# First attention phase: K-low operand zero-padded to all 128 partitions, and the separate residual/scratch buffer folded into the normalised-input and gate-input buffers

A Trainium2 kernel in raw Bass, reviewed for correctness before it was run.

## The reference

~~~python
import numpy as np
import jax
import jax.numpy as jnp
def _softmax(x, axis=-1):
    return jax.nn.softmax(x, axis=axis)
def _gelu(x):
    return jax.nn.gelu(x, approximate=True)
def _silu(x):
    return jax.nn.silu(x)
def _sigmoid(x):
    return jax.nn.sigmoid(x)
def _layernorm(x, axis=-1, eps=1e-05):
    m = jnp.mean(x, axis=axis, keepdims=True)
    v = jnp.var(x, axis=axis, keepdims=True)
    return (x - m) / jnp.sqrt(v + eps)
def _scatter_add(tgt, idx, src, axis=0):
    return tgt.at[idx].add(src)
def _segment_sum(src, seg, n):
    return jax.ops.segment_sum(src, seg, n)
kernel_name = 'mk_hybrid_d1_jaxref_r4_891d67'
def setup_inputs(seed: int=0):
    np.random.seed(seed)
    _w = jnp.asarray
    def _L0_attn_a_setup():
        import jax, jax.numpy as jnp
        import numpy as np
        from math import log2, floor
        HEADS = 16
        DIM_HEAD = 64
        SCALE = DIM_HEAD ** (-0.5)
        def _get_slopes(heads):
            def pow2_slopes(n):
                start = 2 ** (-2 ** (-(log2(n) - 3)))
                return [start * start ** i for i in range(n)]
            if log2(heads).is_integer():
                return pow2_slopes(heads)
            c = 2 ** floor(log2(heads))
            return pow2_slopes(c) + pow2_slopes(2 * c)[0::2][:heads - c]
        key = jax.random.key(seed)
        k1, k2, k3 = jax.random.split(key, 3)
        b, n, dim = (2, 512, 256)
        inner = HEADS * DIM_HEAD
        x = jax.random.normal(k1, (b, n, dim), dtype=jnp.float32)
        w_qkv = jax.random.normal(k2, (dim, 3 * inner), dtype=jnp.float32) * dim ** (-0.5)
        w_out = jax.random.normal(k3, (inner, dim), dtype=jnp.float32) * inner ** (-0.5)
        b_out = jnp.zeros((dim,), dtype=jnp.float32)
        return {'x': x, 'w_qkv': w_qkv, 'w_out': w_out, 'b_out': b_out}
    _L0_attn_a_in = _L0_attn_a_setup()
    def _L0_attn_b_setup():
        import jax, jax.numpy as jnp
        import numpy as np
        INF_APPROX = 1e+30
        ROTARY_BASE = 10000.0
        D_HEAD = 128
        def _rope(x, base=ROTARY_BASE):
            _, length, _, width = x.shape
            half = width // 2
            positions = jnp.arange(length, dtype=x.dtype)
            dims = jnp.arange(half, dtype=x.dtype)
            ang_freqs = jnp.power(base, -dims / half)
            radians = positions[:, None] * ang_freqs[None, :]
            cos = jnp.cos(radians)[None, :, None, :]
            sin = jnp.sin(radians)[None, :, None, :]
            even, odd = jnp.split(x, 2, axis=-1)
            return jnp.concatenate([even * cos - odd * sin, even * sin + odd * cos], axis=-1)
        key = jax.random.key(seed)
        k1, k2, k3, k4, k5 = jax.random.split(key, 5)
        B, T, M, H, D = (2, 1024, 256, 8, 128)
        n_layer = 24
        x = jax.random.normal(k1, (B, T, M), dtype=jnp.float32)
        std_qkv = M ** (-0.5)
        std_o = (M * 2 * n_layer) ** (-0.5)
        w_aq = jnp.zeros((M, H, D), dtype=jnp.float32)
        w_ak = std_qkv * jax.random.normal(k3, (M, H, D), dtype=jnp.float32)
        w_av = std_qkv * jax.random.normal(k4, (M, H, D), dtype=jnp.float32)
        w_ao = std_o * jax.random.normal(k5, (H, D, M), dtype=jnp.float32)
        return {'x': x, 'w_aq': w_aq, 'w_ak': w_ak, 'w_av': w_av, 'w_ao': w_ao}
    _L0_attn_b_in = _L0_attn_b_setup()
    def _L0_ffn_setup():
        import jax, jax.numpy as jnp
        import numpy as np
        B, S, D = (2, 256, 256)
        E, K, I = (8, 2, 256)
        LIMIT = 7.0
        ALPHA = 1.702
        def _swiglu(t, limit):
            glu = jnp.minimum(t[..., ::2], limit)
            lin = jnp.clip(t[..., 1::2], -limit, limit)
            return glu * jax.nn.sigmoid(ALPHA * glu) * (lin + 1.0)
        key = jax.random.key(seed)
        k0, k1, k2, k3 = jax.random.split(key, 4)
        return {'x': jax.random.normal(k0, (B, S, D), jnp.float32), 'norm_w': jnp.ones((D,), jnp.float32), 'gate_w': jax.random.normal(k1, (E, D), jnp.float32) / np.sqrt(D).astype(np.float32), 'gate_b': jnp.zeros((E,), jnp.float32), 'mlp1_w': jax.random.normal(k2, (E, 2 * I, D), jnp.float32) / np.sqrt(D).astype(np.float32), 'mlp1_b': jnp.zeros((E, 2 * I), jnp.float32), 'mlp2_w': jax.random.normal(k3, (E, D, I), jnp.float32) / np.sqrt(I).astype(np.float32), 'mlp2_b': jnp.zeros((E, D), jnp.float32)}
    _L0_ffn_in = _L0_ffn_setup()
    _d = {'L0_attn_a_x': _L0_attn_a_in['x'], 'L0_attn_a_w_qkv': _L0_attn_a_in['w_qkv'], 'L0_attn_a_w_out': _L0_attn_a_in['w_out'], 'L0_attn_a_b_out': _L0_attn_a_in['b_out'], 'L0_attn_b_w_aq': _L0_attn_b_in['w_aq'], 'L0_attn_b_w_ak': _L0_attn_b_in['w_ak'], 'L0_attn_b_w_av': _L0_attn_b_in['w_av'], 'L0_attn_b_w_ao': _L0_attn_b_in['w_ao'], 'L0_ffn_norm_w': _L0_ffn_in['norm_w'], 'L0_ffn_gate_w': _L0_ffn_in['gate_w'], 'L0_ffn_gate_b': _L0_ffn_in['gate_b'], 'L0_ffn_mlp1_w': _L0_ffn_in['mlp1_w'], 'L0_ffn_mlp1_b': _L0_ffn_in['mlp1_b'], 'L0_ffn_mlp2_w': _L0_ffn_in['mlp2_w'], 'L0_ffn_mlp2_b': _L0_ffn_in['mlp2_b']}
    _x0 = _d['L0_attn_a_x']
    _d['L0_attn_a_x'] = jax.random.normal(jax.random.fold_in(jax.random.key(seed), 1), (8, 512, 256), dtype=_x0.dtype)
    del _x0
    return _d
def reference(L0_attn_a_x, L0_attn_a_w_qkv, L0_attn_a_w_out, L0_attn_a_b_out, L0_attn_b_w_aq, L0_attn_b_w_ak, L0_attn_b_w_av, L0_attn_b_w_ao, L0_ffn_norm_w, L0_ffn_gate_w, L0_ffn_gate_b, L0_ffn_mlp1_w, L0_ffn_mlp1_b, L0_ffn_mlp2_w, L0_ffn_mlp2_b):
    def _L0_attn_a_ref(x, w_qkv, w_out, b_out):
        import jax, jax.numpy as jnp
        import numpy as np
        from math import log2, floor
        HEADS = 16
        DIM_HEAD = 64
        SCALE = DIM_HEAD ** (-0.5)
        def _get_slopes(heads):
            def pow2_slopes(n):
                start = 2 ** (-2 ** (-(log2(n) - 3)))
                return [start * start ** i for i in range(n)]
            if log2(heads).is_integer():
                return pow2_slopes(heads)
            c = 2 ** floor(log2(heads))
            return pow2_slopes(c) + pow2_slopes(2 * c)[0::2][:heads - c]
        b, n, _ = x.shape
        qkv = x @ w_qkv
        q, k, v = jnp.split(qkv, 3, axis=-1)
        def to_heads(t):
            return t.reshape(b, n, HEADS, DIM_HEAD).transpose(0, 2, 1, 3)
        q, k, v = map(to_heads, (q, k, v))
        q = q * SCALE
        sim = jnp.einsum('bhid,bhjd->bhij', q, k)
        slopes = jnp.asarray(_get_slopes(HEADS), dtype=sim.dtype)[:, None, None]
        i = jnp.arange(n)
        rel = -jnp.abs(i[None, :] - i[:, None]).astype(sim.dtype)
        sim = sim + rel[None, :, :] * slopes
        causal = jnp.triu(jnp.ones((n, n), dtype=bool), 1)
        mask_value = -jnp.finfo(sim.dtype).max
        sim = jnp.where(causal, mask_value, sim)
        attn = jax.nn.softmax(sim, axis=-1)
        out = jnp.einsum('bhij,bhjd->bhid', attn, v)
        out = out.transpose(0, 2, 1, 3).reshape(b, n, HEADS * DIM_HEAD)
        return out @ w_out + b_out
    def _L0_attn_b_ref(x, w_aq, w_ak, w_av, w_ao):
        import jax, jax.numpy as jnp
        import numpy as np
        INF_APPROX = 1e+30
        ROTARY_BASE = 10000.0
        D_HEAD = 128
        def _rope(x, base=ROTARY_BASE):
            _, length, _, width = x.shape
            half = width // 2
            positions = jnp.arange(length, dtype=x.dtype)
            dims = jnp.arange(half, dtype=x.dtype)
            ang_freqs = jnp.power(base, -dims / half)
            radians = positions[:, None] * ang_freqs[None, :]
            cos = jnp.cos(radians)[None, :, None, :]
            sin = jnp.sin(radians)[None, :, None, :]
            even, odd = jnp.split(x, 2, axis=-1)
            return jnp.concatenate([even * cos - odd * sin, even * sin + odd * cos], axis=-1)
        B, T, M = x.shape
        q = jnp.einsum('btm,mhd->bthd', x, w_aq)
        k = jnp.einsum('btm,mhd->bthd', x, w_ak)
        v = jnp.einsum('btm,mhd->bthd', x, w_av)
        q = _rope(q)
        k = _rope(k)
        s = jnp.einsum('bihd,bjhd->bhij', q, k) / D_HEAD
        i = jnp.arange(T)[:, None]
        j = jnp.arange(T)[None, :]
        mask = (i < j).astype(x.dtype)[None, None, :, :]
        s = s - jnp.asarray(INF_APPROX, x.dtype) * mask
        p = jax.nn.softmax(s, axis=-1)
        o = jnp.einsum('bhij,bjhd->bihd', p, v)
        r = jnp.einsum('bihd,hdm->bim', o, w_ao)
        return r
    def _L0_ffn_ref(x, norm_w, gate_w, gate_b, mlp1_w, mlp1_b, mlp2_w, mlp2_b):
        import jax, jax.numpy as jnp
        import numpy as np
        B, S, D = (2, 256, 256)
        E, K, I = (8, 2, 256)
        LIMIT = 7.0
        ALPHA = 1.702
        def _swiglu(t, limit):
            glu = jnp.minimum(t[..., ::2], limit)
            lin = jnp.clip(t[..., 1::2], -limit, limit)
            return glu * jax.nn.sigmoid(ALPHA * glu) * (lin + 1.0)
        eps = jnp.finfo(x.dtype).eps
        h = x * jax.lax.rsqrt(jnp.mean(x * x, axis=-1, keepdims=True) + eps) * norm_w
        flat = h.reshape(-1, D)
        logits = flat @ gate_w.T + gate_b
        vals, idx = jax.lax.top_k(logits, K)
        wts = jax.nn.softmax(vals, axis=-1)
        t1 = jnp.einsum('td,efd->tef', flat, mlp1_w) + mlp1_b
        act = _swiglu(t1, LIMIT)
        y = jnp.einsum('tei,edi->ted', act, mlp2_w) + mlp2_b
        sel = jnp.take_along_axis(y, idx[:, :, None], axis=1)
        out = jnp.sum(sel * wts[:, :, None], axis=1).reshape(x.shape)
        return x + out
    x = L0_attn_a_x
    x = x + _L0_attn_a_ref(_layernorm(x, axis=-1), L0_attn_a_w_qkv, L0_attn_a_w_out, L0_attn_a_b_out)
    x = x + _L0_ffn_ref(_layernorm(x, axis=-1), L0_ffn_norm_w, L0_ffn_gate_w, L0_ffn_gate_b, L0_ffn_mlp1_w, L0_ffn_mlp1_b, L0_ffn_mlp2_w, L0_ffn_mlp2_b)
    x = x + _L0_attn_b_ref(_layernorm(x, axis=-1), L0_attn_b_w_aq, L0_attn_b_w_ak, L0_attn_b_w_av, L0_attn_b_w_ao)
    x = x + _L0_ffn_ref(_layernorm(x, axis=-1), L0_ffn_norm_w, L0_ffn_gate_w, L0_ffn_gate_b, L0_ffn_mlp1_w, L0_ffn_mlp1_b, L0_ffn_mlp2_w, L0_ffn_mlp2_b)
    return x
_drawn_inputs = setup_inputs
def setup_inputs(seed=0):
    import zlib
    import numpy as np
    out = dict(_drawn_inputs(seed))
    spreads = {'L0_attn_a_b_out': (0.0, 0.1),
     'L0_attn_b_w_aq': (0.0, 0.8),
     'L0_ffn_norm_w': (1.0, 0.2),
     'L0_ffn_gate_b': (0.0, 0.1),
     'L0_ffn_mlp1_b': (0.0, 0.1),
     'L0_ffn_mlp2_b': (0.0, 0.1)}
    factors = {'L0_attn_b_w_ak': 8.0}
    for name, (base, spread) in spreads.items():
        noise = np.random.default_rng([zlib.crc32(name.encode()), seed]).standard_normal(out[name].shape)
        drawn = base * np.exp(spread * noise) if base else spread * noise
        out[name] = jnp.asarray(drawn.astype(out[name].dtype))
    for name, factor in factors.items():
        out[name] = (out[name] * factor).astype(out[name].dtype)
    return out
~~~

## The kernel before

This version passed the check below.

Parts that the change does not touch are left out, as marked.

~~~python
from contextlib import ExitStack
from math import log2
import numpy as np
import concourse.bass as bass
from concourse import mybir
F32 = mybir.dt.float32
F32R = mybir.dt.float32r
I32 = mybir.dt.int32
U32 = mybir.dt.uint32
ALU = mybir.AluOpType
ACT = mybir.ActivationFunctionType
AX = mybir.AxisListType.X
NB, N, D = 8, 512, 256
TT = N // 128
NT = NB * TT
NU = NB * 8
E, HID = 8, 256
NS = 2 * NT + E - 1
NSP = 72
WIDE = 1280
OFF = [0, 128, 384, 768]
PTO = [0, 512, 1024, 896]
PARTS = ((0,), (1, 3), (2,))
LIMIT, ALPHA = 7.0, 1.702
EPS = float(np.finfo(np.float32).eps)
C_ID, C_IOTA, C_TRI, C_P, C_TOK, C_I8 = 0, 128, 256, 384, 385, 417
C_PAD = 432
C_N = 432 + NSP
PLACES = 2 * NT * 128
SPLIT = [(c, kc) for c in (0, 2, 4, 1, 3, 5) for kc in range(2)]
SPLIT_AT = {c: 2 * i + 2 for i, c in enumerate((0, 2, 4, 1, 3, 5))}
STAGED = [16 * (2 if i < 4 else 1) + (96 if i < 2 else 0) for i in range(8)]
def program(nc, T):
    ctx = ExitStack()
    def sem(name):
        return ctx.enter_context(nc.semaphore(name))
    def dram(name, shape):
        return nc.dram_tensor(name, shape, F32).ap()
    with ctx:
        def sb(name, shape, dt=F32, c=ctx):
            return c.enter_context(nc.sbuf_tensor(name, shape, dt))
        bank = [ctx.enter_context(nc.psum_tensor(f"bank{i}", [128, 512], F32)) for i in range(8)]
# ... lines 43 to 67 left out
        WO = sb("WO", [128, 8, D])
# ... lines 69 to 89 left out
                self.a_o, self.a_ss, self.a_hT, self.a_ev = (sem(n + s) for n in ("a_o", "a_ss", "a_hT", "a_ev"))
                self.v_xT, self.v_mx, self.v_nm, self.v_rc = (sem(n + s) for n in ("v_xT", "v_mx", "v_nm", "v_rc"))
                self.v_sc, self.v_x1 = sem("v_sc" + s), sem("v_x1" + s)
                self.v_st = [sem("v_st0" + s), sem("v_st1" + s)]
                self.v_xn, self.v_xl, self.v_h, self.v_lg = (sem(n + s) for n in ("v_xn", "v_xl", "v_h", "v_lg"))
                self.v_top, self.v_w = sem("v_top" + s), sem("v_w" + s)
                self.p_rs = [sem("p_rs0" + s), sem("p_rs1" + s)]
                self.p_r2, self.p_xs = sem("p_r2" + s), sem("p_xs" + s)
                self.d_x = [sem(f"d_x{i}{s}") for i in range(nx)]
                self.d_h, self.d_r = sem("d_h" + s), sem("d_r" + s)
        def gate_buffers(b):
            return (b("st", [128, 2, TT, 6]), b("mv", [128, 2, TT, 2]), b("ve", [128, 2, TT]),
                    b("rstd", [128, 2, TT]), b("xs", [128, TT, D]), b("hh", [128, TT, D]), b("ss", [128, TT]),
                    b("r2", [128, TT]), b("lg", [128, TT, E]), b("v8", [128, TT, E]), b("i8", [128, TT, E], U32),
                    b("if8", [128, TT, E]), b("dv", [128, TT]))
        def top_two(e, q, piece, bt, lg, v8, i8, if8, dv):
            g0 = bt * TT
            if piece == 0:
                e.wait_ge(q.m_lg, bt + 1)
                if bt:
                    e.wait_ge(q.v_w, 3 * bt)
                e.tensor_tensor(lg[:], bank[7][:, 0:TT * E].rearrange("p (t k) -> p t k", k=E),
                                gb[:].rearrange("p (a k) -> p a k", a=1).broadcast_to([128, TT, E]),
                                ALU.add).then_inc(q.v_lg, 1)
            elif piece == 1:
                e.wait_ge(q.v_lg, bt + 1)
                for t in range(TT):
                    e.max(v8[:, t], lg[:, t]).then_inc(q.v_top, 1)
            elif piece == 2:
                e.wait_ge(q.v_top, 11 * bt + 4)
                for t in range(TT):
                    e.max_index(i8[:, t], v8[:, t], lg[:, t]).then_inc(q.v_top, 1)
            elif piece == 3:
                e.wait_ge(q.v_top, 11 * bt + 8)
                e.tensor_copy(if8[:], i8[:]).then_inc(q.v_top, 1)
                e.tensor_tensor(dv[:], v8[:, :, 1], v8[:, :, 0], ALU.subtract).then_inc(q.v_top, 1)
                io = cst[:, C_I8:C_I8 + E].rearrange("p (a k) -> p a k", a=1).broadcast_to([128, TT, E])
                e.wait_ge(q.v_top, 11 * bt + 9)
# ... lines 128 to 130 left out
            else:
                e.wait_ge(q.a_ev, bt + 1)
                e.tensor_scalar(w1[:, g0:g0 + TT], dv[:], 1.0, None, ALU.add).then_inc(q.v_w, 1)
                e.wait_ge(q.v_w, 3 * bt + 1)
                e.reciprocal(w1[:, g0:g0 + TT], w1[:, g0:g0 + TT]).then_inc(q.v_w, 1)
                e.wait_ge(q.v_w, 3 * bt + 2)
                e.tensor_tensor(w2[:, g0:g0 + TT], w1[:, g0:g0 + TT], dv[:], ALU.mult).then_inc(q.v_w, 1)
        def attention_a():
            c = ExitStack()
            def b(name, shape, dt=F32):
                return sb(f"{name}_0", shape, dt, c)
            q = Phase("", 2)
            v_q, v_v, p_kd, p_xb = sem("v_q"), sem("v_v"), sem("p_kd"), sem("p_xb")
            d_tab = [sem(f"d_tab{i}") for i in range(4)]
            with c:
                tab = b("tab", [128, 16, 512])
                X = b("X", [128, 2, TT, D])
                xn = b("xn", [128, TT, D])
                xTh = b("xTh", [128, 2, 512], F32R)
                xTl = b("xTl", [128, 2, 512], F32R)
                QS, KS = (b(f"q{i}", [128, 2, 2, 512], F32R) for i in range(2))
                KL = b("q2", [128, 2, 512], F32R)
                V = b("V", [128, 2, TT, 512])
                P = b("P", [128, 3, WIDE])
                PT = b("PT", [128, 2, WIDE])
                OT = b("OT", [128, 8, 512])
                mx, nm, rs, rc = (b(n, [128, 3, 4]) for n in ("mx", "nm", "rs", "rc"))
                sts, mvs, ves, rstds, xs, hh, ss, r2, lg, v8, i8, if8, dv = gate_buffers(b)
                hT = stage
                def turned(bt, kc):
                    return 2 * bt + kc + 1
                def halves(u, j):
                    return 4 * u + 2 * j + 2
                def tensor(e):
                    def turn4(src, kc, out):
                        for t in range(TT):
                            i = e.transpose(bank[7][:, t * 128:(t + 1) * 128], src[:, t, kc * 128:(kc + 1) * 128], ident)
                        i.then_inc(out, 1)
                    def xpose(bt, kc):
                        e.wait_ge(q.v_xn, 4 * bt + 4)
# ... lines 171 to 177 left out
                    def proj_qk(u, j):
# ... lines 179 to 187 left out
                        if s >= 2 and j and (s - 1) % 4 > 1:
                            e.wait_ge(v_v, 4 * ((s - 1) // 4 + 1) + 2 * ((s - 1) % 4 - 2) + 2)
                        elif s >= 2 and not j and s % 4 > 1 and g < 16:
                            e.wait_ge(v_v, 4 * g + 2 * (s % 4 - 2) + 1)
                        elif u == 0:
                            e.wait_ge(v_v, 3 + j)
                        else:
                            e.wait_ge(v_q, halves(u - 1, j))
                        o = bank[j][:]
                        for kc in range(2):
# ... lines 198 to 202 left out
                    def proj_v(g, t):
# ... lines 204 to 210 left out
                        if g == 0 and t > 1:
                            e.wait_ge(v_v, t - 1)
                        elif g:
                            u = 4 * g - 2 + t // 2
                            e.wait_ge(v_q, halves(u + 2, t % 2))
                        o, ts = bank[t % 2][:], slice(t * 128, (t + 1) * 128)
                        for kc in range(2):
                            h, l = Wh[:, kc, c0:c0 + 512], Wl[:, kc, c0:c0 + 512]
                            e.matmul(o, xTh[:, kc, ts], h, start=kc == 0, stop=False)
                            e.matmul(o, xTh[:, kc, ts], l, start=False, stop=False)
                            i = e.matmul(o, xTl[:, kc, ts], h, start=False, stop=kc == 1)
                        i.then_inc(q.m_v, 1)
                    def scores(h, t):
                        u, hl = divmod(h, 2)
                        k, r = u % 2, slice(64 * hl, 64 * hl + 64)
                        n, w = 4 * h + 3 - t, (t + 1) * 128
                        ts = slice(t * 128, w)
                        o = bank[2 + n % 2][:, 0:w]
                        if t == 3 and hl == 0:
                            e.wait_ge(q.a_q, halves(u, 1))
                            e.wait_ge(v_q, halves(u, 1))
                            e.wait_ge(p_kd, 2 * u + 2)
                        if n > 1:
                            e.wait_ge(q.v_mx, n - 1)
                        e.matmul(o, QS[:, k, hl, ts], KS[:, k, hl, 0:w], start=True, stop=False)
                        e.matmul(o, QS[r, k, hl, ts], KL[r, k, 0:w], start=False, stop=True).then_inc(q.m_s, 1)
                    def turn_p(h, part):
                        n = 3 * h + part
                        o = bank[4 + n % 2]
                        if part == 0:
                            e.wait_ge(q.v_sc, h + 1)
                        if n > 1:
                            e.wait_ge(q.a_pt, n - 1)
                        at = 0
                        for cc in PARTS[part]:
                            for t in range(cc, TT):
                                i = e.transpose(o[:, at:at + 128],
                                                P[:, h % 3, OFF[t] + cc * 128:OFF[t] + cc * 128 + 128], ident)
                                at += 128
                        i.then_inc(q.m_t, 1)
                    def attend(u):
                        g = u // 4
                        e.wait_ge(q.a_pt, 6 * u + 6)
                        if u % 4 == 0:
                            e.wait_ge(v_v, 4 * g + 4)
                        if u:
                            e.wait_ge(q.a_o, u)
# ... lines 258 to 280 left out
                    def gate_turn(bt, kc):
                        e.wait_ge(q.v_h, bt + 1)
                        if kc == 0:
                            e.wait_ge(q.v_x1, 2 * bt + 2)
# ... lines 285 to 352 left out
                def scalar(e):
# ... lines 354 to 364 left out
                    def high(u, j):
                        e.wait_ge(q.m_qk, 2 * u + j + 1)
                        if u > 1:
                            e.wait_ge(q.m_s, 8 * u - 8)
                            if j:
                                e.wait_ge(p_kd, 2 * u - 2)
                        for hl in range(2):
                            own = slice(64 * hl, 64 * hl + 64)
                            e.copy((QS, KS)[j][own, u % 2, hl], bank[j][own, :]).then_inc(q.a_q, 1)
                    def exps(h):
                        pb = h % 3
# ... lines 376 to 385 left out
                        e.wait_ge(q.m_t, n + 1)
                        if h > 1 and part == 0:
                            e.wait_ge(q.m_o, h // 2)
                        e.copy(PT[:, h % 2, PTO[cs[0]]:PTO[cs[0]] + w], bank[4 + n % 2][:, 0:w]).then_inc(q.a_pt, 1)
                    def heads(u):
                        e.wait_ge(q.m_o, u + 1)
                        if u > 7:
                            e.wait_ge(q.m_y, 2 * (u // 8))
                        e.copy(OT[:, u % 8], bank[6][:]).then_inc(q.a_o, 1)
                    def squares(bt):
                        e.wait_ge(q.v_xl, 4 * bt + 4)
                        if bt:
                            e.wait_ge(q.d_r, 16 * bt)
                        for t in range(TT):
                            i = e.activation(xs[:, t], xn[:, t], ACT.Square, accum_out=ss[:, t:t + 1])
                        i.then_inc(q.a_ss, 1)
                    def gate_high(bt, kc):
                        e.wait_ge(q.m_h, 2 * bt + kc + 1)
                        if kc == 0 and bt:
                            e.wait_ge(q.m_lg, bt)
                        if kc == 0 and bt == 0:
                            e.wait_ge(a_bh, 1)
                            e.wait_ge(v_bl, 1)
                        e.copy(hT[:, kc], bank[7][:]).then_inc(q.a_hT, 1)
                    def ratio(bt):
                        e.wait_ge(q.v_top, 11 * bt + 10)
                        e.activation(dv[:], dv[:], ACT.Exp).then_inc(q.a_ev, 1)
                    e.wait_ge(d_cst, 32)
                    x_high(0, 0)
# ... lines 415 to 457 left out
                def vector(e):
# ... lines 459 to 464 left out
                    def stats(w, bt, t):
                        if t == 0 and w == 0:
                            e.wait_ge(q.d_x[bt % 2], 16 * (bt // 2) + 16)
                        elif t == 0:
                            e.wait_ge(q.v_x1, 2 * bt + 2)
                        e.bn_stats(sts[:, w, t], X[:, bt % 2, t]).then_inc(q.v_st[w], 1)
                    def gather_stats(w, bt):
                        e.wait_ge(q.v_st[w], 5 * bt + 4)
                        for t in range(TT):
                            i = e.bn_aggr(mvs[:, w, t], sts[:, w, t])
                        i.then_inc(q.v_st[w], 1)
                    def normal(w, bt, t):
                        if t == 0:
                            e.wait_ge(q.p_rs[w], 2 * bt + 2)
                            if w == 0 and bt > 1:
                                e.wait_ge(q.v_h, bt - 1)
                                e.wait_ge(q.p_xs, bt - 1)
                            elif w:
                                e.wait_ge(q.m_x, turned(min(bt + 1, NB - 1), 1))
                        e.tensor_scalar(xn[:, t], X[:, bt % 2, t], mvs[:, w, t, 0:1], rstds[:, w, t:t + 1],
                                        ALU.subtract, ALU.mult).then_inc((q.v_xn, q.v_xl)[w], 1)
                    def gate_in(bt, t):
                        if t == 0:
                            e.wait_ge(q.p_r2, 2 * bt + 2)
                            if bt == 0:
                                e.wait_ge(d_gw, 48)
                            else:
                                e.wait_ge(q.d_h, 16 * bt)
                                e.wait_ge(q.m_h, 2 * bt)
                        i = e.scalar_tensor_tensor(hh[:, t], xn[:, t], r2[:, t:t + 1], nw[:], ALU.mult, ALU.mult)
                        if t == TT - 1:
                            i.then_inc(q.v_h, 1)
                    def x_low(bt, kc):
                        e.wait_ge(q.a_xT, turned(bt, kc))
                        e.tensor_tensor(xTl[:, kc], bank[7][:], xTh[:, kc].bitcast(F32),
                                        ALU.subtract).then_inc(q.v_xT, 1)
                    def low(u, j):
                        k = u % 2
                        for hl in range(2):
                            own, other = (slice(64 * i, 64 * i + 64) for i in (hl, 1 - hl))
                            H = (QS, KS)[j][own, k, hl]
                            L = KL[own, k] if j else QS[other, k, hl]
                            e.wait_ge(q.a_q, halves(u, j) - 1 + hl)
                            e.tensor_tensor(L, bank[j][own, :], H.bitcast(F32), ALU.subtract).then_inc(v_q, 1)
                    def v_copy(g, t):
                        e.wait_ge(q.m_v, 4 * g + t + 1)
                        if g > 1 and t == 0:
                            e.wait_ge(q.m_o, 4 * g - 4)
                        e.tensor_copy(V[:, g % 2, t], bank[t % 2][:]).then_inc(v_v, 1)
                    def maxima(h, t):
                        pb, n, w = h % 3, 4 * h + 3 - t, (t + 1) * 128
                        e.wait_ge(q.m_s, n + 1)
                        if h > 2 and t == 3:
                            e.wait_ge(q.m_t, 3 * h - 6)
                        if h < 16 and h % 4 == 0 and t == 3:
                            e.wait_ge(d_tab[h // 4], 16)
                        e.tensor_tensor_reduce(out=P[:, pb, OFF[t]:OFF[t] + w], in0=bank[2 + n % 2][:, 0:w],
                                               in1=tab[:, h % 16, 512 - w:512], scale=1.0, scalar=-3e38, op0=ALU.add,
                                               op1=ALU.max, accum_out=mx[:, pb, t:t + 1]).then_inc(q.v_mx, 1)
                    def negate(h):
                        e.wait_ge(q.v_mx, 4 * h + 4)
# ... lines 526 to 535 left out
                    def residual(bt, half):
                        k = bt % 2
                        e.wait_ge(q.m_y, 2 * bt + half + 1)
                        e.wait_ge(p_xb, 4 * bt + 4)
                        xh = X[:, k, 2 * half:2 * half + 2]
                        e.tensor_tensor(xh, bank[7][:].rearrange("p (t d) -> p t d", t=2), xh,
                                        ALU.add).then_inc(q.v_x1, 1)
                    def between(u, s):
                        bt, p = divmod(u, 8)
# ... lines 545 to 560 left out
                            elif at == 51:
                                top_two(e, q, 3, bt - 1, lg, v8, i8, if8, dv)
                            elif at == 53:
                                top_two(e, q, 4, bt - 1, lg, v8, i8, if8, dv)
                        if bt + 1 < NB:
                            if at in (35, 36, 37, 38):
                                stats(0, bt + 1, at - 35)
                            elif at == 39:
                                gather_stats(0, bt + 1)
                            elif at in (45, 46, 47, 48):
                                normal(0, bt + 1, at - 45)
                    e.memset(mhalf[:], -0.5).then_inc(v_mh, 1)
                    e.wait_ge(d_cst, 32)
                    for t in range(TT):
                        stats(0, 0, t)
                    gather_stats(0, 0)
                    for t in range(TT):
                        normal(0, 0, t)
                    x_low(0, 0)
                    x_low(0, 1)
                    for n in range(6):
                        split(n)
                    for t in range(TT):
                        v_copy(0, t)
                    low(0, 0)
# ... lines 586 to 636 left out
                def gpsimd(e):
                    def deviation(w, bt):
                        e.wait_ge(q.v_st[w], 5 * bt + 5)
                        e.tensor_scalar(ves[:, w], mvs[:, w, :, 1], 1e-5, None, ALU.add).then_inc(q.p_rs[w], 1)
                        e.wait_ge(q.p_rs[w], 2 * bt + 1)
                        e.tensor_tensor(rstds[:, w], ves[:, w], mhalf[:], ALU.pow).then_inc(q.p_rs[w], 1)
                    def add_bias(bt):
                        e.wait_ge(q.v_xn, 4 * bt + 4)
                        for t in range(TT):
                            e.tensor_tensor(X[:, bt % 2, t], X[:, bt % 2, t], bout[:], ALU.add).then_inc(p_xb, 1)
                    def copy_k(u):
                        bt, p = divmod(u - 2, 8)
                        if u == 0:
                            e.wait_ge(p_xb, 4)
                        elif p == 2 and bt > 0:
                            e.wait_ge(q.p_rs[1], 2 * bt)
                        elif p == 3 and bt > 0:
                            e.wait_ge(q.p_r2, 2 * bt)
                            e.wait_ge(q.p_xs, bt)
                        elif p == 4 and bt + 1 < NB:
                            e.wait_ge(q.p_rs[0], 2 * bt + 4)
                        elif p == 5 and bt + 1 < NB:
                            e.wait_ge(p_xb, 4 * bt + 8)
                        if u > 1:
                            e.wait_ge(q.m_s, 8 * u - 8)
                        for hl in range(2):
                            own, other = (slice(64 * i, 64 * i + 64) for i in (hl, 1 - hl))
                            if u or hl:
                                e.wait_ge(p_kd, 2 * u + hl)
                            e.wait_ge(q.a_q, 4 * u + 3 + hl)
                            e.tensor_copy(KS[other, u % 2, hl], KS[own, u % 2, hl].bitcast(F32)).then_inc(p_kd, 1)
                    def mean_square(bt):
                        e.wait_ge(q.a_ss, bt + 1)
                        e.tensor_scalar(ves[:, 1], ss[:], 1.0 / D, EPS, ALU.mult, ALU.add).then_inc(q.p_r2, 1)
                        e.wait_ge(q.p_r2, 2 * bt + 1)
                        e.tensor_tensor(r2[:], ves[:, 1], mhalf[:], ALU.pow).then_inc(q.p_r2, 1)
                    def residual(bt):
                        e.wait_ge(q.v_h, bt + 1)
                        e.tensor_tensor(xs[:], X[:, bt % 2], xn[:], ALU.add).then_inc(q.p_xs, 1)
                    e.wait_ge(d_cst, 32)
                    e.wait_ge(v_mh, 1)
                    deviation(0, 0)
                    add_bias(0)
                    copy_k(0)
                    copy_k(1)
                    for u in range(NU):
                        bt, p = divmod(u, 8)
                        if p == 3 and bt:
                            e.wait_ge(p_kd, 2 * u + 4)
                            residual(bt - 1)
                        if u + 2 < NU:
                            copy_k(u + 2)
                            if 0 < p < 5:
                                e.wait_ge(p_kd, 2 * u + 6)
                        if p == 1 and bt:
                            deviation(1, bt - 1)
                        if p == 2 and bt:
                            mean_square(bt - 1)
                        if p == 3 and bt + 1 < NB:
                            deviation(0, bt + 1)
                        if p == 4 and bt + 1 < NB:
                            add_bias(bt + 1)
                    deviation(1, NB - 1)
                    mean_square(NB - 1)
                    residual(NB - 1)
                def sync(e):
                    def store(bt):
                        e.wait_ge(q.v_h, bt + 1)
                        e.dma_start(hDv[0][bt], hh[:]).then_inc(q.d_h, 16)
                        e.wait_ge(q.p_xs, bt + 1)
                        e.dma_start(rDv[0][bt], xs[:]).then_inc(q.d_r, 16)
                    e.dma_start(cst[:], T["c_cst"]).then_inc(d_cst, 16)
                    e.dma_start(bout[:], T["b_out"].partition_broadcast(128)).then_inc(d_cst, 16)
                    e.dma_start(X[:, 0], T["x"][0].rearrange("(t p) d -> p t d", p=128)).then_inc(q.d_x[0], 16)
                    for n in range(12):
                        cn, kc = SPLIT[n]
                        if n == 8:
                            for i in range(4):
                                e.dma_start(tab[:, 4 * i:4 * i + 4], T["tab"][0][:, 4 * i:4 * i + 4]).then_inc(d_tab[i], 16)
                            e.dma_start(nw[:], T["norm_w"].partition_broadcast(128)).then_inc(d_gw, 16)
                            e.dma_start(gw[:], T["gate_wT"]).then_inc(d_gw, 16)
                            e.dma_start(gb[:], T["gate_b"].partition_broadcast(128)).then_inc(d_gw, 16)
                            e.dma_start(WO[:], T["wo"][0]).then_inc(d_wo, 16)
# ... lines 720 to 727 left out
                    for bt in range(NB):
                        if bt:
                            store(bt - 1)
                        if bt + 1 < NB:
                            if bt:
                                e.wait_ge(q.p_xs, bt)
                            e.dma_start(X[:, (bt + 1) % 2], T["x"][bt + 1].rearrange("(t p) d -> p t d", p=128)).then_inc(
                                q.d_x[(bt + 1) % 2], 16)
# ... lines 736 to 747 left out
        def attention_b(experts_finals):
# ... lines 749 to 754 left out
            with c:
                tab = b("tab", [128, 3, 512])
                X = b("X", [128, 3, TT, D])
                xn = b("xn", [128, TT, D])
                xTh = b("xTh", [128, 2, 512], F32R)
                xTl = b("xTl", [128, 2, 512], F32R)
                Qh, Ql, Kh, Kl = (b(f"q{i}", [128, 2, 512], F32R) for i in range(4))
                V = b("V", [128, 2, TT, 512])
                P = b("P", [128, 2, WIDE])
                PT = b("PT", [128, 2, WIDE])
                OT = b("OT", [128, 8, 512])
                mx, nm, rs, rc = (b(n, [128, 2, 4]) for n in ("mx", "nm", "rs", "rc"))
                sts, mvs, ves, rstds, xs, hh, ss, r2, lg, v8, i8, if8, dv = gate_buffers(b)
                xl = b("xl", [128, TT, D])
                rp = b("rp", [128, 2, 2, 512])
                rf = b("rf", [128, 2, 512])
                yg = b("yg", [128, 4, 2, D])
                hT = stage
                def turned(bt, kc):
                    return 2 * bt + kc + 1
                def experts_over(e):
                    for s, n in experts_finals:
                        e.wait_ge(s, n)
                def tensor(e):
                    def turn4(src, kc, out):
                        for t in range(TT):
                            i = e.transpose(bank[7][:, t * 128:(t + 1) * 128], src[:, t, kc * 128:(kc + 1) * 128], ident)
# ... lines 782 to 833 left out
                    def scores(u, t):
# ... lines 835 to 844 left out
                        e.matmul(o, Qh[:, k, ts], Kl[:, k, 0:w], start=False, stop=False)
                        e.matmul(o, Ql[:, k, ts], Kh[:, k, 0:w], start=False, stop=True).then_inc(q.m_s, 1)
                    def turn_p(u, part):
                        n = 3 * u + part
# ... lines 849 to 889 left out
                    def gate_turn(bt, kc):
                        e.wait_ge(q.v_h, bt + 1)
                        if kc == 0:
                            e.wait_ge(q.v_x1, 2 * bt + 2)
# ... lines 894 to 953 left out
                def scalar(e):
# ... lines 955 to 960 left out
                    def high(u):
                        for j, H in enumerate((Qh, Kh)):
                            e.wait_ge(p_rf, 2 * u + j + 1)
                            if u > 1 and j == 0:
                                e.wait_ge(q.m_s, 4 * u - 4)
                            e.copy(H[:, u % 2], rf[:, j]).then_inc(q.a_q, 1)
                    def v_copies(g):
# ... lines 968 to 993 left out
                    def squares(bt):
                        e.wait_ge(q.v_xl, 4 * bt + 4)
                        if bt:
                            e.wait_ge(q.d_r, 16 * bt)
                        for t in range(TT):
                            i = e.activation(xs[:, t], xl[:, t], ACT.Square, accum_out=ss[:, t:t + 1])
                        i.then_inc(q.a_ss, 1)
                    def gate_high(bt, kc):
                        e.wait_ge(q.m_h, 2 * bt + kc + 1)
                        if kc == 0 and bt:
                            e.wait_ge(q.m_lg, bt)
                        e.copy(hT[:, kc], bank[7][:]).then_inc(q.a_hT, 1)
                    def ratio(bt):
                        e.wait_ge(q.v_top, 11 * bt + 10)
                        e.activation(dv[:], dv[:], ACT.Exp).then_inc(q.a_ev, 1)
                    experts_over(e)
                    x_high(0, 0)
# ... lines 1011 to 1046 left out
                def vector(e):
                    def combine(bt, n):
# ... lines 1049 to 1055 left out
                        e.scalar_tensor_tensor(x, yg[:, t, j], (w1, w2)[j][:, g:g + 1], x, ALU.mult,
                                               ALU.add).then_inc(v_cb, 1)
                    def stats(w, bt, t):
                        if t == 0 and w == 0:
                            e.wait_ge(v_cb, 8 * bt + 8)
                        elif t == 0:
                            e.wait_ge(q.v_x1, 2 * bt + 2)
                        e.bn_stats(sts[:, w, t], X[:, bt % 3, t]).then_inc(q.v_st[w], 1)
                    def gather_stats(w, bt):
                        e.wait_ge(q.v_st[w], 5 * bt + 4)
# ... lines 1066 to 1068 left out
                    def normal(w, bt, t):
                        if t == 0:
# ... lines 1071 to 1073 left out
                            elif w and bt:
                                e.wait_ge(q.p_xs, bt)
                        e.tensor_scalar((xn, xl)[w][:, t], X[:, bt % 3, t], mvs[:, w, t, 0:1], rstds[:, w, t:t + 1],
                                        ALU.subtract, ALU.mult).then_inc((q.v_xn, q.v_xl)[w], 1)
                    def gate_in(bt, t):
                        if t == 0:
                            e.wait_ge(q.p_r2, 2 * bt + 2)
                            if bt:
                                e.wait_ge(q.d_h, 16 * bt)
                                e.wait_ge(q.m_h, 2 * bt)
                        i = e.scalar_tensor_tensor(hh[:, t], xl[:, t], r2[:, t:t + 1], nw[:], ALU.mult, ALU.mult)
                        if t == TT - 1:
                            i.then_inc(q.v_h, 1)
                    def x_low(bt, kc):
                        e.wait_ge(q.a_xT, turned(bt, kc))
# ... lines 1089 to 1100 left out
                    def maxima(u, t):
                        pb, n, w = u % 2, 4 * u + 3 - t, (t + 1) * 128
                        e.wait_ge(q.m_s, n + 1)
                        if u > 1 and t == 3:
                            e.wait_ge(q.m_t, 3 * u - 3)
                        e.tensor_tensor_reduce(out=P[:, pb, OFF[t]:OFF[t] + w], in0=bank[2 + n % 2][:, 0:w],
                                               in1=tab[:, 0, 512 - w:512], scale=1.0, scalar=-3e38, op0=ALU.add,
                                               op1=ALU.max, accum_out=mx[:, pb, t:t + 1]).then_inc(q.v_mx, 1)
                    def negate(u):
                        e.wait_ge(q.v_mx, 4 * u + 4)
# ... lines 1111 to 1120 left out
                    def residual(bt, half):
                        e.wait_ge(q.m_y, 2 * bt + half + 1)
                        xh = X[:, bt % 3, 2 * half:2 * half + 2]
                        e.tensor_tensor(xh, bank[7][:].rearrange("p (t d) -> p t d", t=2), xh,
                                        ALU.add).then_inc(q.v_x1, 1)
                    def between(u, s):
                        bt, p = divmod(u, 8)
# ... lines 1128 to 1235 left out
                def gpsimd(e):
                    def deviation(w, bt):
                        e.wait_ge(q.v_st[w], 5 * bt + 5)
                        e.tensor_scalar(ves[:, w], mvs[:, w, :, 1], 1e-5, None, ALU.add).then_inc(q.p_rs[w], 1)
                        e.wait_ge(q.p_rs[w], 2 * bt + 1)
                        e.tensor_tensor(rstds[:, w], ves[:, w], mhalf[:], ALU.pow).then_inc(q.p_rs[w], 1)
                    def mean_square(bt):
                        e.wait_ge(q.a_ss, bt + 1)
                        e.tensor_scalar(ves[:, 1], ss[:], 1.0 / D, EPS, ALU.mult, ALU.add).then_inc(q.p_r2, 1)
                        e.wait_ge(q.p_r2, 2 * bt + 1)
                        e.tensor_tensor(r2[:], ves[:, 1], mhalf[:], ALU.pow).then_inc(q.p_r2, 1)
                    def residual(bt):
                        e.wait_ge(q.v_h, bt + 1)
                        e.tensor_tensor(xs[:], X[:, bt % 3], xl[:], ALU.add).then_inc(q.p_xs, 1)
                    def rope(u, j):
                        e.wait_ge(v_rp, 2 * u + j + 1)
                        if u:
                            e.wait_ge(q.a_q, 2 * (u - 1) + j + 1)
                            e.wait_ge(p_lo, 2 * (u - 1) + j + 1)
                        e.tensor_tensor(rf[:, j], rp[:, j, 0], rp[:, j, 1], ALU.add).then_inc(p_rf, 1)
                    def low(u):
                        for j, (H, L) in enumerate(((Qh, Ql), (Kh, Kl))):
                            e.wait_ge(q.a_q, 2 * u + j + 1)
                            if u > 1 and j == 0:
                                e.wait_ge(q.m_s, 4 * u - 4)
                            e.tensor_tensor(L[:, u % 2], rf[:, j], H[:, u % 2].bitcast(F32), ALU.subtract).then_inc(p_lo, 1)
                    experts_over(e)
# ... lines 1263 to 1293 left out
                def fetch(e, bt):
# ... lines 1295 to 1298 left out
                    if bt > 2:
                        e.wait_ge(q.p_xs, bt - 2)
                    e.dma_start(X[:, bt % 3], rDv[0][bt]).then_inc(q.d_x[bt % 3], 16)
                def sync(e):
                    def store(bt):
                        e.wait_ge(q.v_h, bt + 1)
                        e.dma_start(hDv[1][bt], hh[:]).then_inc(q.d_h, 16)
                        e.wait_ge(q.p_xs, bt + 1)
# ... lines 1307 to 1331 left out
        def experts(ph, attention_finals):
# ... lines 1333 to 1337 left out
            with c:
# ... lines 1339 to 1341 left out
                BR = b("BR", [2, E * 768], F32R)
# ... lines 1343 to 1357 left out
                G = b("G", [128, 4, D])
# ... lines 1359 to 1362 left out
                AT = b("AT", [128, 2, 2, 128])
                Y = b("Y", [128, 2, D])
# ... lines 1365 to 1788 left out
def kernel(**inputs):
# ... lines 1790 to 1815 left out
    for name, a in arrays.items():
        a = _np.ascontiguousarray(a)
        feed[f"in_{name}"] = a
        t[name] = nc.dram_tensor(f"in_{name}", a.shape, _mybir.dt.from_np(a.dtype), kind="ExternalInput").ap()
    t["out"] = nc.dram_tensor("out_0", (NB, N, D), F32, kind="ExternalOutput").ap()
# ... lines 1821 to 1827 left out
~~~

## The change

The second score matmul is to contract over all 128 partitions, as the first one does. `KL` therefore gets a plane per head of the pair, and the other head's 64 rows are zeroed once at the start. The 4 KiB per partition this costs is paid for by dropping `xs` from the first attention phase: the squares write their throwaway output into `hh`, and the residual is formed in place in `xn` and stored from there. The waits on `d_h`, `m_h` and `d_r` move to the instructions that now reuse those buffers.

~~~diff
--- before.py
+++ after.py
@@ -98,9 +98,9 @@
                 self.d_x = [sem(f"d_x{i}{s}") for i in range(nx)]
                 self.d_h, self.d_r = sem("d_h" + s), sem("d_r" + s)
         def gate_buffers(b):
             return (b("st", [128, 2, TT, 6]), b("mv", [128, 2, TT, 2]), b("ve", [128, 2, TT]),
-                    b("rstd", [128, 2, TT]), b("xs", [128, TT, D]), b("hh", [128, TT, D]), b("ss", [128, TT]),
+                    b("rstd", [128, 2, TT]), b("hh", [128, TT, D]), b("ss", [128, TT]),
                     b("r2", [128, TT]), b("lg", [128, TT, E]), b("v8", [128, TT, E]), b("i8", [128, TT, E], U32),
                     b("if8", [128, TT, E]), b("dv", [128, TT]))
         def top_two(e, q, piece, bt, lg, v8, i8, if8, dv):
             g0 = bt * TT
@@ -139,24 +139,24 @@
             c = ExitStack()
             def b(name, shape, dt=F32):
                 return sb(f"{name}_0", shape, dt, c)
             q = Phase("", 2)
-            v_q, v_v, p_kd, p_xb = sem("v_q"), sem("v_v"), sem("p_kd"), sem("p_xb")
+            v_q, v_v, p_kd, p_xb, v_kz = (sem(n) for n in ("v_q", "v_v", "p_kd", "p_xb", "v_kz"))
             d_tab = [sem(f"d_tab{i}") for i in range(4)]
             with c:
                 tab = b("tab", [128, 16, 512])
                 X = b("X", [128, 2, TT, D])
                 xn = b("xn", [128, TT, D])
                 xTh = b("xTh", [128, 2, 512], F32R)
                 xTl = b("xTl", [128, 2, 512], F32R)
                 QS, KS = (b(f"q{i}", [128, 2, 2, 512], F32R) for i in range(2))
-                KL = b("q2", [128, 2, 512], F32R)
+                KL = b("q2", [128, 2, 2, 512], F32R)
                 V = b("V", [128, 2, TT, 512])
                 P = b("P", [128, 3, WIDE])
                 PT = b("PT", [128, 2, WIDE])
                 OT = b("OT", [128, 8, 512])
                 mx, nm, rs, rc = (b(n, [128, 3, 4]) for n in ("mx", "nm", "rs", "rc"))
-                sts, mvs, ves, rstds, xs, hh, ss, r2, lg, v8, i8, if8, dv = gate_buffers(b)
+                sts, mvs, ves, rstds, hh, ss, r2, lg, v8, i8, if8, dv = gate_buffers(b)
                 hT = stage
                 def turned(bt, kc):
                     return 2 * bt + kc + 1
                 def halves(u, j):
@@ -221,20 +221,22 @@
                             i = e.matmul(o, xTl[:, kc, ts], h, start=False, stop=kc == 1)
                         i.then_inc(q.m_v, 1)
                     def scores(h, t):
                         u, hl = divmod(h, 2)
-                        k, r = u % 2, slice(64 * hl, 64 * hl + 64)
+                        k = u % 2
                         n, w = 4 * h + 3 - t, (t + 1) * 128
                         ts = slice(t * 128, w)
                         o = bank[2 + n % 2][:, 0:w]
+                        if h == 0 and t == 3:
+                            e.wait_ge(v_kz, 2)
                         if t == 3 and hl == 0:
                             e.wait_ge(q.a_q, halves(u, 1))
                             e.wait_ge(v_q, halves(u, 1))
                             e.wait_ge(p_kd, 2 * u + 2)
                         if n > 1:
                             e.wait_ge(q.v_mx, n - 1)
                         e.matmul(o, QS[:, k, hl, ts], KS[:, k, hl, 0:w], start=True, stop=False)
-                        e.matmul(o, QS[r, k, hl, ts], KL[r, k, 0:w], start=False, stop=True).then_inc(q.m_s, 1)
+                        e.matmul(o, QS[:, k, hl, ts], KL[:, k, hl, 0:w], start=False, stop=True).then_inc(q.m_s, 1)
                     def turn_p(h, part):
                         n = 3 * h + part
                         o = bank[4 + n % 2]
                         if part == 0:
@@ -394,11 +396,12 @@
                         e.copy(OT[:, u % 8], bank[6][:]).then_inc(q.a_o, 1)
                     def squares(bt):
                         e.wait_ge(q.v_xl, 4 * bt + 4)
                         if bt:
-                            e.wait_ge(q.d_r, 16 * bt)
+                            e.wait_ge(q.d_h, 16 * bt)
+                            e.wait_ge(q.m_h, 2 * bt)
                         for t in range(TT):
-                            i = e.activation(xs[:, t], xn[:, t], ACT.Square, accum_out=ss[:, t:t + 1])
+                            i = e.activation(hh[:, t], xn[:, t], ACT.Square, accum_out=ss[:, t:t + 1])
                         i.then_inc(q.a_ss, 1)
                     def gate_high(bt, kc):
                         e.wait_ge(q.m_h, 2 * bt + kc + 1)
                         if kc == 0 and bt:
@@ -476,10 +479,9 @@
                     def normal(w, bt, t):
                         if t == 0:
                             e.wait_ge(q.p_rs[w], 2 * bt + 2)
                             if w == 0 and bt > 1:
-                                e.wait_ge(q.v_h, bt - 1)
-                                e.wait_ge(q.p_xs, bt - 1)
+                                e.wait_ge(q.d_r, 16 * bt - 16)
                             elif w:
                                 e.wait_ge(q.m_x, turned(min(bt + 1, NB - 1), 1))
                         e.tensor_scalar(xn[:, t], X[:, bt % 2, t], mvs[:, w, t, 0:1], rstds[:, w, t:t + 1],
                                         ALU.subtract, ALU.mult).then_inc((q.v_xn, q.v_xl)[w], 1)
@@ -502,9 +504,9 @@
                         k = u % 2
                         for hl in range(2):
                             own, other = (slice(64 * i, 64 * i + 64) for i in (hl, 1 - hl))
                             H = (QS, KS)[j][own, k, hl]
-                            L = KL[own, k] if j else QS[other, k, hl]
+                            L = KL[own, k, hl] if j else QS[other, k, hl]
                             e.wait_ge(q.a_q, halves(u, j) - 1 + hl)
                             e.tensor_tensor(L, bank[j][own, :], H.bitcast(F32), ALU.subtract).then_inc(v_q, 1)
                     def v_copy(g, t):
                         e.wait_ge(q.m_v, 4 * g + t + 1)
@@ -569,8 +571,10 @@
                                 gather_stats(0, bt + 1)
                             elif at in (45, 46, 47, 48):
                                 normal(0, bt + 1, at - 45)
                     e.memset(mhalf[:], -0.5).then_inc(v_mh, 1)
+                    e.memset(KL[64:128, :, 0].bitcast(F32), 0.0).then_inc(v_kz, 1)
+                    e.memset(KL[0:64, :, 1].bitcast(F32), 0.0).then_inc(v_kz, 1)
                     e.wait_ge(d_cst, 32)
                     for t in range(TT):
                         stats(0, 0, t)
                     gather_stats(0, 0)
@@ -671,9 +675,9 @@
                         e.wait_ge(q.p_r2, 2 * bt + 1)
                         e.tensor_tensor(r2[:], ves[:, 1], mhalf[:], ALU.pow).then_inc(q.p_r2, 1)
                     def residual(bt):
                         e.wait_ge(q.v_h, bt + 1)
-                        e.tensor_tensor(xs[:], X[:, bt % 2], xn[:], ALU.add).then_inc(q.p_xs, 1)
+                        e.tensor_tensor(xn[:], X[:, bt % 2], xn[:], ALU.add).then_inc(q.p_xs, 1)
                     e.wait_ge(d_cst, 32)
                     e.wait_ge(v_mh, 1)
                     deviation(0, 0)
                     add_bias(0)
@@ -703,9 +707,9 @@
                     def store(bt):
                         e.wait_ge(q.v_h, bt + 1)
                         e.dma_start(hDv[0][bt], hh[:]).then_inc(q.d_h, 16)
                         e.wait_ge(q.p_xs, bt + 1)
-                        e.dma_start(rDv[0][bt], xs[:]).then_inc(q.d_r, 16)
+                        e.dma_start(rDv[0][bt], xn[:]).then_inc(q.d_r, 16)
                     e.dma_start(cst[:], T["c_cst"]).then_inc(d_cst, 16)
                     e.dma_start(bout[:], T["b_out"].partition_broadcast(128)).then_inc(d_cst, 16)
                     e.dma_start(X[:, 0], T["x"][0].rearrange("(t p) d -> p t d", p=128)).then_inc(q.d_x[0], 16)
                     for n in range(12):
@@ -763,10 +767,11 @@
                 P = b("P", [128, 2, WIDE])
                 PT = b("PT", [128, 2, WIDE])
                 OT = b("OT", [128, 8, 512])
                 mx, nm, rs, rc = (b(n, [128, 2, 4]) for n in ("mx", "nm", "rs", "rc"))
-                sts, mvs, ves, rstds, xs, hh, ss, r2, lg, v8, i8, if8, dv = gate_buffers(b)
+                sts, mvs, ves, rstds, hh, ss, r2, lg, v8, i8, if8, dv = gate_buffers(b)
                 xl = b("xl", [128, TT, D])
+                xs = b("xs", [128, TT, D])
                 rp = b("rp", [128, 2, 2, 512])
                 rf = b("rf", [128, 2, 512])
                 yg = b("yg", [128, 4, 2, D])
                 hT = stage
~~~

## The check

The check is the build for the chip, then a run in the instruction-level simulator with its race detector on. The run must end, and the outputs must be finite and agree with the reference within bounds. The ways it can end:

A. it passes
B. a data race: two accesses to the same memory (SBUF, PSUM or DRAM) that nothing orders, a PSUM bank conflict among them
C. a semaphore race: a wait that different increments can meet, or an increment or clear that is not ordered with a wait and can change what the wait sees
D. deadlock or hang: instructions wait on each other for ever, whether the build finds the cycle, the simulator stops, or the run times out
E. NaN or inf turns up in an output or on the way
F. wrong values: finite, but they differ from the reference by more than the check allows
G. a read of memory that was never written or still holds another tile's data, or an access out of bounds
H. the build refuses the kernel: no space, an operand or instruction that the hardware rules do not allow, or a check of the builder such as low-precision accumulation
I. the chip stops the program with an error

## The review, before the run

**Space.** `KL` grows from 2·512·4 = 4096 to 8192 bytes per partition, and `xs` (4·256·4 = 4096) leaves. The net is zero. In the second attention phase `xs` only moves behind `xl`. One semaphore, `v_kz`, is added.

**KL values.** For hl=0 the own rows are 0:64 and `KL[64:128, :, 0]` is zeroed; for hl=1 it is the mirror. `low` writes only `KL[own, k, hl]`. The second product is Qhigh·Klow + Qlow·0, the same sum as before. All 128 rows of `QS[:, k, hl]` are written: own rows by `high`, other rows by `low(u, 0)`.

**KL ordering.** `e.wait_ge(v_kz, 2)` comes before the first score, and two memsets increment it. `v_q >= 4u+4` covers both K-low halves. Reuse of slot k follows from `high` waiting `m_s >= 8u-8`, then `a_q`, then `low`. Safe.

**Memset dtype.** The zeros are written through `.bitcast(F32)` into a tile that an F32R matmul reads. A builder rule on F32R producers could object; zero is exact in either format.

**hh.** Writers are `squares(bt)` and then `gate_in(bt)`; readers are `gate_turn` and the `hDv` store.
- `squares(bt)` waits `d_h >= 16*bt` and `m_h >= 2*bt`, so both readers of bt-1 are done.
- `gate_in` follows the squares through `a_ss`, `mean_square` and `p_r2 >= 2*bt+2`. Safe.
- Both new waits depend on work of an earlier batch, so no cycle appears.

**xn, ordinary trips.** The order on VectorE is normal(0,bt+1), normal(1,bt), gate_in(bt). GpSimd then runs `residual(bt)` in place and sync stores `xn`.
- The residual waits `v_h >= bt+1`, so `gate_in` and, before it, the squares have finished reading.
- The next writer is normal(0,bt+2). Its wait `e.wait_ge(q.d_r, 16 * bt - 16)`, with its own index, covers exactly the store two batches back: normal(0,2) needs 16, and normal(0,7) needs 96, which is store(5).
- This does not hang. The store is issued ahead of the X load that `stats(0, bt+1)` already needs at step 35, before step 45.

**xn, last trip.** This place deserves the least trust. normal(1,bt) has no wait on `d_r`; it relies on normal(0,bt+1) having run earlier on VectorE with one. For bt=7 there is no normal(0,8), because `if bt + 1 < NB` excludes it.

The writes to `xn` around there are normal(0,7), normal(1,6), residual(6) and normal(1,7). store(6), `e.dma_start(rDv[0][bt], xn[:])`, reads `xn` between the last two. It is complete only at `d_r = 112`.

normal(1,7) waits for two things:
- `p_rs[1] >= 16`, from GpSimd's `deviation(1, 7)`. GpSimd has passed `p_xs >= 7` in `copy_k(61)`, so residual(6) itself is ordered. `p_xs` starts the store and does not end it.
- `m_x >= turned(7, 1) = 16`, from the transposes of batch 7, which go back to normal(0,7) and `d_r >= 96` only.

`gate_in(6)` on VectorE waits `d_h >= 96`, which is another transfer. The old `squares(7)` waited `d_r >= 112`; that wait is gone, and it came after normal(1,7) anyway. In the old code the DMA read `xs`, so the unseen tail of `vector` had no reason to wait on `d_r`.

No visible edge orders store(6)'s read before normal(1,7)'s write. In time the store is issued in head pair 3 of batch 7 and the write comes after the whole batch. The values would probably be right, but a detector that asks for an ordering should report it.

**Semaphores.** `d_r` still totals 128. Its waits at 16..96 are unambiguous, since the next store cannot be issued until the earlier wait has passed. store(6) and store(7) can overlap, which matters only to a wait at 112, and none is seen.

**Numerics.** The in-place add has an exactly aliased output and input, so the stored residual is unchanged.

Chances: A 0.11, B 0.74, C 0.02, D 0.02, E 0.01, F 0.02, G 0.01, H 0.06, I 0.01.

Forecast: B

## The result

The version failed with a data race.

~~~text
RaceCondition: Single-core race (core 0)
WRITE(xn_0) without proper synchronization with prior op READ(xn_0) that updates d_r to 112, but this WRITE only waited on d_r >= 96. The prior op is SDMA packets on HWDGE queue of SP (qSPDynamicHW) engines 0,1,2,3,4,5,6,7,8,9,10,11,12,13,14,15 (#46 on engine 0).
Prior Instruction I-39716 :  SP DMACopy wait:S[p_xs]>=7 out=[dt.float32@rD0_set+786432:[[256, 128], [32768, 4], [1, 256]]] in=[dt.float32@xn_0_set:[[1024, 128], [256, 4], [1, 256]]] queue=qSPDynamicHW mode=Copy oob_is_err=True cce_op=AluOpType.bypass single_packet=False ant_dge_precooked=True  update:S[d_r]+=16
Current Instruction I-32188 : DVE TensorScalarPtr wait:S[m_x]>=16 out=[dt.float32@xn_0_set:[[1024, 128], [1, 256]]] in=[dt.float32@X_0_set+1024:[[2048, 128], [1, 256]], dt.float32@mv_0_set+8:[[16, 128], [1, 1]], dt.float32@rstd_0_set+4:[[8, 128], [1, 1]]] op0=AluOpType.subtract reverse0=False op1=AluOpType.mult reverse1=False apply_transpose=False is_tensor_scalar_addr=False is_scalar_tensor_tensor=False is_tensor_tensor_scan=False negate_second_output=False  update:S[v_xl]++1
~~~

## The repair

A later version passed the same check. Against the failing version:

~~~diff
--- before.py
+++ after.py
@@ -477,18 +477,20 @@
                             i = e.bn_aggr(mvs[:, w, t], sts[:, w, t])
                         i.then_inc(q.v_st[w], 1)
                     def normal(w, bt, t):
                         if t == 0:
                             e.wait_ge(q.p_rs[w], 2 * bt + 2)
                             if w == 0 and bt > 1:
                                 e.wait_ge(q.d_r, 16 * bt - 16)
                             elif w:
                                 e.wait_ge(q.m_x, turned(min(bt + 1, NB - 1), 1))
+                                if bt == NB - 1:
+                                    e.wait_ge(q.d_r, 16 * bt)
                         e.tensor_scalar(xn[:, t], X[:, bt % 2, t], mvs[:, w, t, 0:1], rstds[:, w, t:t + 1],
                                         ALU.subtract, ALU.mult).then_inc((q.v_xn, q.v_xl)[w], 1)
                     def gate_in(bt, t):
                         if t == 0:
                             e.wait_ge(q.p_r2, 2 * bt + 2)
                             if bt == 0:
                                 e.wait_ge(d_gw, 48)
                             else:
                                 e.wait_ge(q.d_h, 16 * bt)
~~~

## Why

The change makes `xn` the source of the residual store: `e.dma_start(rDv[0][bt], xn[:]).then_inc(q.d_r, 16)`. Every later write to `xn` must therefore follow the completion of that transfer. Two uses of the VectorE function `normal` are at issue, `normal(0, ·)` and `normal(1, ·)`. Only the first received a wait: `e.wait_ge(q.d_r, 16 * bt - 16)` stands under `if w == 0 and bt > 1`.

For most batches that is enough. `normal(1, bt)` waits for `m_x` at the transposes of batch bt+1, and these follow `normal(0, bt+1)`. That call waited for `d_r >= 16*(bt+1) - 16 = 16*bt`, which is the end of store(bt-1). So `normal(1, bt)` inherits the ordering it needs.

The last batch has no successor. The code in `between` runs `normal(0, bt + 1, ...)` only `if bt + 1 < NB`, and the wait in `normal` is clamped by `min(bt + 1, NB - 1)`. `normal(1, 7)` therefore inherits only what `normal(0, 7)` waited for, 16·7 − 16 = 96, the end of store(5). It needs 16·7 = 112, the end of store(6).

The tool's message fits this trip and no other:
- The read is the SP store with `wait:S[p_xs]>=7`, so bt+1 = 7. Its DRAM offset 786432 is 6·512·256, batch 6. The seventh store brings `d_r` to 112.
- The write increments `v_xl`, so w = 1. `m_x>=16` would fit bt = 6 as well as 7 because of the clamp. The input `X_0_set+1024` settles it: each half of `X` holds 4·256 = 1024 elements, so this is the odd half with t = 0, hence bt = 7.
- "only waited on d_r >= 96" is the wait of `normal(0, 7)`.

The order in `xn` is `normal(0,7)`, the transposes of batch 7, `normal(1,6)`, `residual(6)` in place, store(6), `normal(1,7)`. `residual(6)` itself is ordered before the last write: GpSimd passes `p_xs >= 7` in `copy_k(61)` before `deviation(1, 7)`, which brings `p_rs[1]` to 16. But `p_xs` only lets the store begin. Nothing on the way to that write waits for its end.

Before the change the DMA read `xs`, whose first writer in a batch, `squares`, waited `e.wait_ge(q.d_r, 16 * bt)`, for the last batch too. When `xs` was removed, that wait became one on `d_h` and `m_h`, right for `hh`. The value 112 then had no waiter among the lines shown; the old one came after `normal(1,7)` in any case, since `squares` first waits for `v_xl`.

The repair adds two lines under `elif w:`, namely `if bt == NB - 1:` and `e.wait_ge(q.d_r, 16 * bt)`. They put a wait for 112 on VectorE before the t = 0 write, and t = 1 to 3 follow on the same engine. This is a cure, not a silencing: the DMA has finished reading before the write starts.

The wait is unambiguous, because store(7) needs `residual(7)`, which needs `gate_in(7)`, which follows `normal(1,7)`. It cannot hang on that path either, since store(6) needs nothing from `normal(1,7)`. Both added lines belong to the cure.

The padded `KL`, the memsets with `v_kz`, the squares into `hh` and the moved `xs` of the second phase are untouched by the repair, and the later version passed with them. They have nothing to do with the fault. No run shows whether any stored value was wrong before the detector stopped the program.

## On a chip

It could do harm: if store(6) were still reading when `normal(1,7)` writes, batch 6 of `rD` would take normalised values of batch 7. The Trainium skill's "DMA: Bandwidth & Descriptors" says that only the full completion semaphore shows a transfer is done. By the code, the store can be issued in the fourth head pair of batch 7 and the write comes after that batch's output residual, so a real overlap looks unlikely; no chip run is shown.

## The review in hindsight

The review forecast B and named the pair that the tool reported: store(6) reading `xn` and `normal(1,7)` writing it, with 112 needed and 96 waited for. The step that decided it was "For bt=7 there is no normal(0,8), because `if bt + 1 < NB` excludes it." It had first worked out that `normal(1,bt)` has no wait on `d_r` of its own and lives on the one in `normal(0,bt+1)`, then asked where that loan ends.

It also separated the two semaphores correctly: "`p_xs` starts the store and does not end it." That ruled out the apparent protection through `copy_k(61)` and `p_rs[1]`. It noted that the old wait for 112 sat in `squares` and had disappeared, and that another transfer's `d_h` gives no cover.

The doubts about the memset into an F32R tile, the space and a hang were kept low, and the repaired version passed with those lines unchanged. No real flaw stands out.

## What to carry to other kernels

When a DMA's source moves to another buffer, list every writer of the new buffer and find for each the wait on that DMA's completion semaphore; a wait on the old buffer's writer does not move with it. Where one writer is covered only through an earlier instruction of the next trip, test the last trip, in which that instruction does not exist. A semaphore that allows a transfer to start says nothing about when it has finished reading.
